# A change to a kernel

A Trainium2 kernel in raw Bass. Each change is traced through the code before it is run; then its result is given, and at the end why.

## The inputs

From the reference program:

~~~python
kernel_name = 'mk_gnn_preln_d4_gnn_r64_4ec2b2'
~~~

The reference program's inputs, by name, type and shape:

~~~text
x: float32 [100000, 32]
src: int32 [25000]
dst: int32 [25000]
edge_attr_16: float32 [25000, 16]
edge_attr_3: float32 [25000, 3]
L0_gnn_mu: float32 [32, 3]
L0_gnn_sigma: float32 [32, 3]
L0_gnn_W: float32 [32, 32]
L0_gnn_b: float32 [32]
L1_gnn_W1: float32 [64, 32, 32]
L1_gnn_R1: float32 [32, 32]
L1_gnn_b1: float32 [32]
L1_gnn_g1: float32 [32]
L1_gnn_be1: float32 [32]
L1_gnn_W2: float32 [64, 32, 32]
L1_gnn_R2: float32 [32, 32]
L1_gnn_b2: float32 [32]
L1_gnn_g2: float32 [32]
L1_gnn_be2: float32 [32]
L1_gnn_W3: float32 [64, 32, 32]
L1_gnn_R3: float32 [32, 32]
L1_gnn_b3: float32 [32]
L1_gnn_g3: float32 [32]
L1_gnn_be3: float32 [32]
L3_gnn_w1a: float32 [48, 96]
L3_gnn_b1a: float32 [96]
L3_gnn_w1b: float32 [96, 96]
L3_gnn_b1b: float32 [96]
L3_gnn_w2a: float32 [128, 48]
L3_gnn_b2a: float32 [48]
L3_gnn_w2b: float32 [48, 32]
L3_gnn_b2b: float32 [32]
~~~

## The kernel

This version passes the check below. Parts that the changes do not touch are left out, as marked.

~~~python
from contextlib import ExitStack
import concourse.bass as bass
from concourse import mybir
F32, BF16, I32 = mybir.dt.float32, mybir.dt.bfloat16, mybir.dt.int32
ACT, ALU, AX = mybir.ActivationFunctionType, mybir.AluOpType, mybir.AxisListType
N, F, E = 100000, 32, 25000
P, Q = 128, 4
BLOCKS = 50
EC = BLOCKS * P
EP = Q * EC
ROWS = EP // P
HR = ROWS // 2
FULL = E // P
REST = E - FULL * P
NB = N // Q // BLOCKS
NP = NB // 4
TW = F + 2
# ... lines 18 to 33 left out
def after(e, sem, n):
    if not isinstance(n, int) or n > 0:
        e.wait_ge(sem, n)
def each_block(e, step):
    for j in (1, 2):
        step(2 * j - 2, 0, j)
        step(2 * j - 1, 1, j)
    with e.Fori(3, BLOCKS // 2 + 1) as j:
        step(2 * j - 2, 0, j)
        step(2 * j - 1, 1, j)
def each_block_ahead(e, head, body):
# ... lines 45 to 58 left out
def staged(e, *stages):
# ... lines 60 to 62 left out
        for lag, step in stages:
# ... lines 64 to 76 left out
def ln_centre(pe, s, n, t, i, g):
    after(pe, s["x" + n], i + 1)
    after(pe, s["h" + n], i)
    pe.matmul(t["cen"], g["centre"], t["x"], start=True, stop=True).then_inc(s["cen" + n], 1)
def ln_square(act, s, n, t, i):
    after(act, s["cen" + n], i + 1)
    act.activation(t["sq"], t["cen"], ACT.Square).then_inc(s["sq" + n], 1)
def ln_mean(pe, s, n, t, i, g):
    after(pe, s["sq" + n], i + 1)
    pe.matmul(t["var"], g["mean"], t["sq"], start=True, stop=True).then_inc(s["var" + n], 1)
def ln_root(act, s, n, t, i, g):
    after(act, s["var" + n], i + 1)
    act.activation(t["sd"], t["var"], ACT.Sqrt, bias=g["V"]["eps"]).then_inc(s["sd" + n], 1)
# ... lines 90 to 97 left out
def sems(c, nc, phase, names):
# ... lines 99 to 111 left out
def tiles(t, i):
    return t[:, :].rearrange("p (q b) -> p q b", q=Q)[:, :, bass.ds(i, 1)].rearrange("p q b -> p (q b)")
def copy(e, out, in_):
    return e.tensor_scalar(out, in_, 0.0, None, ALU.add)
LN = "x cen sq var sd rs h"
def ln_sems(n):
    return " ".join(a + n for a in LN.split())
def ln_tensor(pe, s, n, t, i, g):
    after(pe, s["x" + n], i + 1)
    after(pe, s["h" + n], i)
    pe.matmul(t["cen"], g["centre"], t["x"], start=True, stop=True).then_inc(s["cen" + n], 1)
    after(pe, s["sq" + n], i + 1)
    pe.matmul(t["var"], g["mean"], t["sq"], start=True, stop=True).then_inc(s["var" + n], 1)
def ln_scalar(act, s, n, t, i, g):
    after(act, s["cen" + n], i + 1)
    act.activation(t["sq"], t["cen"], ACT.Square).then_inc(s["sq" + n], 1)
    after(act, s["var" + n], i + 1)
    act.activation(t["sd"], t["var"], ACT.Sqrt, bias=g["V"]["eps"]).then_inc(s["sd" + n], 1)
def ln_vector(dve, s, n, t, i):
    after(dve, s["sd" + n], i + 1)
    dve.reciprocal(t["rs"], t["sd"]).then_inc(s["rs" + n], 1)
    after(dve, s["rs" + n], i + 1)
    dve.scalar_tensor_tensor(t["h"], t["cen"], 0.0, t["rs"], ALU.max, ALU.mult).then_inc(s["h" + n], 1)
def stage_indices(e, s, st, k, j, table, i):
    e.tensor_copy(st[:, k, :], tiles(table, i)).then_inc(s[f"stg{k}"], 1)
    e.wait_ge(s[f"stg{k}"], 1)
    after(e, s[f"stg{k}"], j)
# ... lines 139 to 143 left out
GATHER = "stg0 stg1 got0 got1"
def scan_phase(nc, g, tag, arrays):
    same, first, carry = g["same"], g["first"], g["carry"]
    n = len(arrays)
    with ExitStack() as c:
        s = sems(c, nc, tag, "scan x c copied")
        x = g["sb"](c, tag + "_x", [P, n])
        pc = g["psum"](c, tag + "_pc", [P, n])
# ... lines 152 to 171 left out
def setup(nc, g):
    a, V, BD, sb, psum = g["a"], g["V"], g["BD"], g["sb"], g["psum"]
    same, last, first, MSG, ident = g["same"], g["last"], g["first"], g["MSG"], g["ident"]
    srcflat, sameflat, lastflat = g["srcflat"], g["sameflat"], g["lastflat"]
    HS, HDW = g["HS"], g["HDW"][:, :, :, :].rearrange("p b w c -> p (b w c)")
    with ExitStack() as c:
# ... lines 178 to 188 left out
        et = sb(c, "et", [P, ROWS])
# ... lines 190 to 196 left out
        pw = psum(c, "pw", [P, 2, P])
# ... lines 198 to 225 left out
        def _(e):
# ... lines 227 to 233 left out
            with nc.allow_non_contiguous_dma(reason="one word per tile or feature"):
                before, behind = column(a["dst"][P - 1:FULL * P:P]), column(a["dst"][P:E:P])
# ... lines 236 to 288 left out
        def _(e):
            e.memset(zero[:, :], 0.0).then_inc(s["zero"], 1)
            e.memset(xw[:, :, :, F:F + 1], float(EP)).then_inc(s["wide"], 1)
            e.memset(xw[:, :, :, F + 1:TW], 0.0).then_inc(s["wide"], 1)
# ... lines 293 to 299 left out
        def _(e):
            e.wait_ge(s["const"], 32)
            e.wait_ge(s["lastf"], 3)
            for n, w in enumerate((0, 1, 4)):
                after(e, s["trc"], n)
                for h in range(2):
                    mm = e.transpose(pt[:, h, 0:HR], rf[:, w, h, :], ident[0:HR, 0:HR])
                mm.then_inc(s["tr"], 1)
            e.wait_ge(s["tails"], 32)
            for h, p in ((0, pd), (1, pd2)):
                for d in range(3):
                    mm = e.transpose(p[:, d, 0:HR], p3r[:, h, :].rearrange("r (c d) -> r c d", d=3)[:, :, d], ident[0:HR, 0:HR])
            mm.then_inc(s["p3t"], 1)
            e.wait_ge(s["vec"], 16 * len(placed))
            e.transpose(pw[0:DH, 0, 0:DH], w1b[:, :], ident[0:DH, 0:DH]).then_inc(s["wT"], 1)
            e.wait_ge(s["wTc"], 1)
            e.matmul(pw[0:DH, 1, 0:DI], w1bT[:, :], w2bot[:, :], start=True, stop=True).then_inc(s["wc"], 1)
            e.wait_ge(s["wcc"], 1)
            e.matmul(pw[0:DI, 0, 0:1], w2bot[:, :], b1bc[:, :], start=True, stop=True).then_inc(s["wc"], 1)
        @block.vector
        def _(e):
            e.memset(ri[:, 0], PADROW)
            e.memset(ri[:, 1], N)
            e.memset(hb[:, :, :], N).then_inc(s["clear"], 1)
# ... lines 324 to 340 left out
            e.tensor_scalar(real[:, :, :], rf[:, 1], float(N), None, ALU.is_lt).then_inc(s["lastf"], 1)
# ... lines 342 to 352 left out
            e.tensor_scalar(g["inI"][:, :], g["dstE"][:, :], float(N - 1), None, ALU.min)
            for n, (t, scale, add, far) in enumerate(((g["slotI"], TW // 2, F // 2, SLOTS + 8), (g["outI"], 1, 0, N + 8))):
                e.tensor_scalar(et[:, :], g["dstE"][:, :], float(scale), float(add - far), ALU.mult, ALU.add).then_inc(s["slot"], 1)
                e.wait_ge(s["slot"], 3 * n + 1)
                e.tensor_tensor(et[:, :], et[:, :], g["lastE"][:, :], ALU.mult).then_inc(s["slot"], 1)
                e.wait_ge(s["slot"], 3 * n + 2)
                e.tensor_scalar(t[:, :], et[:, :], float(far), None, ALU.add).then_inc(s["slot"], 1)
# ... lines 360 to 374 left out
            e.tensor_copy(w1bT[:, :], pw[0:DH, 0, 0:DH]).then_inc(s["wTc"], 1)
            e.wait_ge(s["wc"], 1)
            e.tensor_copy(wc[:, :], pw[0:DH, 1, 0:DI]).then_inc(s["wcc"], 1)
            e.wait_ge(s["wc"], 2)
            e.tensor_copy(bcv[:, :], pw[0:DI, 0, 0:1]).then_inc(s["wcc"], 1)
# ... lines 380 to 390 left out
def degrees(nc, g):
    a, sb, psum, MSG, ident = g["a"], g["sb"], g["psum"], g["MSG"], g["ident"]
    scan_phase(nc, g, "cnt", [MSG])
    with ExitStack() as c:
        s = sems(c, nc, "deg", "fix eidx flat rows tr cnt pairs sd rd stg0 stg1 sent0 sent1")
        cr = sb(c, "cr", [HR, 2, P])
        pt = psum(c, "pt", [P, 2, P])
        sd, eidx = sb(c, "sdc", [P, ROWS]), sb(c, "eidx", [P, ROWS])
        pairs = sb(c, "pairs", [P, BLOCKS, Q, 2])
        st, pv = sb(c, "st", [P, 2, Q], I32), sb(c, "pv", [P, 2, Q, 2])
        block = c.enter_context(nc.Block())
        @block.sync
        def _(e):
            e.dma_start(eidx[:, :], a["eidx"]).then_inc(s["eidx"], 16)
            e.wait_ge(s["fix"], 1)
            for q in range(Q):
                e.dma_start(g["cntflat"][q * EC:(q + 1) * EC].rearrange("(o n) -> o n", o=1), MSG[32 * q:32 * q + 1, :]).then_inc(s["flat"], 16)
            e.wait_ge(s["flat"], 16 * Q)
            for h in range(2):
                e.dma_start(cr[:, h, :], g["cntflat"][h * HR * P:(h + 1) * HR * P].rearrange("(r c) -> r c", c=P)).then_inc(s["rows"], 16)
# ... lines 411 to 415 left out
        def _(e):
            e.wait_ge(s["rows"], 32)
            for h in range(2):
                mm = e.transpose(pt[:, h, 0:HR], cr[:, h, :], ident[0:HR, 0:HR])
            mm.then_inc(s["tr"], 1)
        @block.vector
        def _(e):
# ... lines 423 to 427 left out
            e.wait_ge(s["eidx"], 16)
            byblock = pairs[:, :, :, :].rearrange("p b q w -> p w q b")
            e.tensor_copy(byblock[:, 0], eidx[:, :].rearrange("p (q b) -> p q b", q=Q)).then_inc(s["pairs"], 1)
# ... lines 431 to 434 left out
        def _(e):
            slots = g["table"].rearrange("n (h w) -> (n h) w", w=2)
            e.wait_ge(s["pairs"], 2)
            def step(i, k, j):
                after(e, s[f"sent{k}"], 64 * (j - 1))
                e.tensor_copy(pv[:, k], pairs[:, bass.ds(i, 1)].rearrange("p b q w -> p (b q) w")).then_inc(s[f"stg{k}"], 1)
                e.tensor_copy(st[:, k, :], tiles(g["slotI"], i)).then_inc(s[f"stg{k}"], 1)
                e.wait_ge(s[f"stg{k}"], 1)
                after(e, s[f"stg{k}"], 2 * j)
                for q in range(Q):
                    e.indirect_dma_start(slots, bass.IndirectOffsetOnAxis(ap=st[:, k, q:q + 1], axis=0), pv[:, k, q, :], None,
                                         bounds_check=SLOTS - 1, oob_is_err=False).then_inc(s[f"sent{k}"], 16)
            each_block(e, step)
            for k in range(2):
                e.wait_ge(s[f"sent{k}"], 64 * (BLOCKS // 2))
# ... lines 450 to 573 stand in the diff
                after(e, s["sc"], i + 1)
                after(e, s["sum"], i)
# ... lines 576 to 598 stand in the diff
        gx, st = sb(c, "gx", [P, 2, 2, Q, TW]), sb(c, "st", [P, 2, 2, Q], I32)
        gc = sb(c, "gc", [P, 2, Q, F])
        tb, tc = sb(c, "tb", [NP, 2, Q, 4, TW]), sb(c, "tc", [NP, 4, Q, F])
        xe, sqe, sde, he = sb(c, "xe", [P, 2, 2 * P]), sb(c, "sqe", [P, 2 * P]), sb(c, "sde", [P, 2 * P]), sb(c, "he", [P, 2 * P])
        xz, sqz, sdz, hz = sb(c, "xz", [P, 2, NB]), sb(c, "sqz", [P, NB]), sb(c, "sdz", [P, NB]), sb(c, "hz", [P, 2, NB])
        tab = g["table"][0:N, :].rearrange("(q b p n) w -> b p q (n w)", q=Q, b=BLOCKS, p=NP)
        def te(k):
            return {"x": xe[:, k], "cen": cene[:, :], "sq": sqe[:, :], "var": vare[:, :], "sd": sde[:, :], "rs": sde[:, :], "h": he[:, :]}
        def tz(k):
            return {"x": xz[:, k], "cen": cenz[:, :], "sq": sqz[:, :], "var": varz[:, :], "sd": sdz[:, :], "rs": sdz[:, :], "h": hz[:, k]}
        block = c.enter_context(nc.Block())
        @block.gpsimd
        def _(e):
            def step(i, k, j):
                after(e, s["ptr"], i - 1)
                e.tensor_copy(st[:, k, 0, :], tiles(g["srcI"], i)).then_inc(s[f"stg{k}"], 1)
                e.tensor_copy(st[:, k, 1, :], tiles(g["dstI"], i)).then_inc(s[f"stg{k}"], 1)
                e.wait_ge(s[f"stg{k}"], 1)
                after(e, s[f"stg{k}"], 2 * j)
                for w in range(2):
                    for q in range(Q):
                        e.indirect_dma_start(gx[:, k, w, q, :], None, g["table"],
                                             bass.IndirectOffsetOnAxis(ap=st[:, k, w, q:q + 1], axis=0)).then_inc(s[f"got{k}"], 16)
            each_block(e, step)
        @block.sync
        def _(e):
            def load(i, k, j):
                after(e, s["tc"], i - 1)
                e.dma_start(tb[:, k].rearrange("p q n w -> p q (n w)"), tab[bass.ds(i, 1)].rearrange("b p q w -> (b p) q w")).then_inc(s[f"tb{k}"], 16)
            def store(i, k, j):
                after(e, s["xe"], i + 1)
                e.dma_start(g["xsd"][bass.ds(i, 1)].rearrange("b p c -> (b p) c"), xe[:, k]).then_inc(s[f"xs{k}"], 16)
                after(e, s["xz"], i + 1)
# ... lines 632 to 690 stand in the diff
        block = c.enter_context(nc.Block())
        @block.vector
        def _(e):
            e.tensor_scalar(z[:, 0], g["cntS"][:, :], 1.0, None, ALU.max).then_inc(s["m"], 1)
            e.tensor_scalar(z[:, 1], g["cntS"][:, :], 0.5, None, ALU.is_gt).then_inc(s["z"], 1)
            e.wait_ge(s["sd"], 1)
            e.reciprocal(z[:, 0], z[:, 0]).then_inc(s["r"], 1)
            e.wait_ge(s["z"], 1)
            e.wait_ge(s["r"], 1)
            e.tensor_tensor(g["dinvS"][:, :], z[:, 0], z[:, 1], ALU.mult)
# ... lines 701 to 704 left out
def spline(nc, g, l):
    a, V, BD, sb, psum, ident = g["a"], g["V"], g["BD"], g["sb"], g["psum"], g["ident"]
    HS, MSG, basis = g["HS"], g["MSG"], g["basis"]
    with ExitStack() as c:
        s = sems(c, nc, f"sp{l}", "w " + GATHER + " yi0 yi1 yo0 yo1 ex ev lk ey hs hsd t1 t4 cf tt ttc y prod red m mw "
                 "zh zr zv zl zy st ag")
        px, pt = psum(c, "px", [P, P]), psum(c, "ptm", [P, P])
        ptt = psum(c, "ptt", [P, Q, P])
        py = [psum(c, f"py{n}", [P, BANK]) for n in range(2)]
        pm, pz = psum(c, "pm", [P, P]), psum(c, "pz", [P, NB])
        Wl = sb(c, "Wl", [P, 16, F])
        gx, st = sb(c, "gx", [P, 2, Q, F]), sb(c, "st", [P, 2, Q], I32)
# ... lines 717 to 723 left out
        def _(e):
            if l > 1:
                each_block(e, lambda i, k, j: gather(e, s, st, k, j, i, g["ptrI"], g["runs"], gx, s["ex"]))
        @block.sync
        def _(e):
# ... lines 729 to 731 left out
            def load(i, k, j):
                after(e, s["zy"], i - 1)
                e.dma_start(yz[:, k], g["yf"][bass.ds(i + (l - 1) * BLOCKS, 1)].rearrange("b p c -> (b p) c")).then_inc(s[f"yi{k}"], 16)
            def store(i, k, j):
                after(e, s["zy"], i + 1)
                e.dma_start(g["yf"][bass.ds(i + l * BLOCKS, 1)].rearrange("b p c -> (b p) c"), zv[:, k]).then_inc(s[f"yo{k}"], 16)
            staged(e, (0, load), (1, store))
            for k in range(2):
                e.wait_ge(s[f"yo{k}"], 16 * (BLOCKS // 2))
        @block.tensor
        def _(e):
            e.wait_ge(s["w"], 64)
            def dense(i, k, j):
                after(e, s["zh"], i + 1)
                after(e, s["zv"], i)
                e.matmul(pz[:, :], BD[f"R{l}"], yz[:, k], start=True, stop=True).then_inc(s["zr"], 1)
            def sources(i, k, j):
# ... lines 749 to 751 left out
                e.matmul(px[:, :], gx[:, k, :, :], ident, start=False, stop=True).then_inc(s["ex"], 1)
            def rows(i, k, j):
                after(e, s["hs"], i + 1)
                after(e, s["t4"], i)
                e.transpose(pt[:, :], hs[:, :], ident).then_inc(s["t1"], 1)
            def columns(i, k, j):
                after(e, s["t4"], i + 1)
                after(e, s["ttc"], i)
                for q in range(Q):
                    mm = e.transpose(ptt[:, q, :], T4[:, q].rearrange("p k f -> p (k f)"), ident)
                mm.then_inc(s["tt"], 1)
            def product(q):
                def step(i, k, j):
                    if q == 0:
                        after(e, s["ttc"], i + 1)
                    after(e, s["prod"], Q * i + q - 1)
                    e.matmul(py[q % 2][:, :], TT[:, k, q, :], Wl[:, :, :], start=True, stop=True).then_inc(s["y"], 1)
                return step
            def messages(i, k, j):
                after(e, s["red"], Q * (i + 1))
                after(e, s["mw"], i)
                e.transpose(pm[:, :], msg[:, :, :], ident).then_inc(s["m"], 1)
            tile = [(1, product(q)) for q in range(Q)]
            staged(e, tile[0], tile[1], *([(0, sources)] if l > 1 else []), (0, rows), tile[2], (0, columns), tile[3],
                   (0, dense), (1, messages))
        @block.scalar
        def _(e):
# ... lines 779 to 781 left out
            def layer(i, k, j):
                after(e, s["ex"], i + 1)
# ... lines 784 to 790 left out
            def columns(i, k, j):
                after(e, s["tt"], i + 1)
                after(e, s["y"], Q * (i - 1))
                e.copy(TT[:, k], ptt[:, :, :]).then_inc(s["ttc"], 1)
            def dense(i, k, j):
                after(e, s["zr"], i + 1)
                after(e, s["st"], i - 1)
                after(e, s[f"yo{k}"], 16 * (j - 1))
                e.activation(zv[:, k], pz[:, :], ACT.Identity, bias=V[f"b{l}"]).then_inc(s["zv"], 1)
            staged(e, *([(1, layer), (1, states)] if l > 1 else []), (1, columns), (0, norm), (1, dense))
        @block.vector
        def _(e):
# ... lines 803 to 809 left out
            def states(i, k, j):
                if l > 1:
                    after(e, s["hs"], i + 1)
                    copy(e, at(HS, i), hs[:, :]).then_inc(s["hsd"], 1)
                else:
                    after(e, s["t1"], i)
                    copy(e, hs[:, :], at(HS, i)).then_inc(s["hs"], 1)
# ... lines 817 to 829 left out
            def dense(i, k, j):
                if l < 3:
                    after(e, s["zl"], i + 1)
                e.tensor_tensor(zv[:, k], zv[:, k], yz[:, k], ALU.add).then_inc(s["zy"], 1)
            def statistics(i, k, j):
                after(e, s["zy"], i + 1)
                e.bn_stats(g["stats"][:, bass.ds(i, 1), :].rearrange("p b c -> p (b c)"), zv[:, k]).then_inc(s["st"], 1)
            def product(q):
                def step(i, k, j):
# ... lines 839 to 846 left out
            def reduction(q):
                def step(i, k, j):
                    if q == 0:
                        after(e, s["m"], i)
                    after(e, s["prod"], Q * i + q + 1)
                    e.tensor_reduce(msg[:, q, :], prod[:, q % 2].rearrange("p k f -> p f k"), AX.X, ALU.add).then_inc(s["red"], 1)
                return step
            def write(i, k, j):
                after(e, s["m"], i + 1)
                copy(e, at(MSG, i), pm[:, :]).then_inc(s["mw"], 1)
# ... lines 857 to 860 left out
            e.wait_ge(s["st"], BLOCKS)
            e.bn_aggr(g["agg"][:, 0:2], g["stats"][:, :, :].rearrange("p b (t c) -> p (b t) c", c=3)).then_inc(s["ag"], 1)
def run_end(nc, g, l):
    V, BD, sb, psum, ident = g["V"], g["BD"], g["sb"], g["psum"], g["ident"]
    HDW, MSG, agg = g["HDW"], g["MSG"], g["agg"]
    with ExitStack() as c:
        s = sems(c, nc, f"re{l}", "mt t ag r0 r1 x v lk y ym st norm p q f n")
# ... lines 868 to 870 left out
        stats, sums = sb(c, "st2", [P, 2, BLOCKS, 6]), sb(c, "sums", [P, 2, 2])
# ... lines 872 to 876 left out
        def _(e):
            def store(i, k, j):
# ... lines 879 to 885 left out
        def _(e):
            def rows(i, k, j):
                after(e, s["mt"], i + 1)
                after(e, s["ag"], i - 1)
                e.transpose(pt[:, k, 0:P], mt[:, k, :], ident).then_inc(s["t"], 1)
# ... lines 891 to 899 left out
        def _(e):
            def body(i, k, j):
                after(e, s["x"], i + 1)
                after(e, s["y"], i - 1)
                e.activation(v[:, k], px[:, :, :], ACT.Identity, bias=V[f"b{l}"]).then_inc(s["v"], 1)
# ... lines 905 to 969 left out
def hops_start(nc, g):
    V, BD, sb, psum, ident, HS, HDW, MSG = g["V"], g["BD"], g["sb"], g["psum"], g["ident"], g["HS"], g["HDW"], g["MSG"]
    with ExitStack() as c:
# ... lines 973 to 975 left out
        gx, st = sb(c, "gx", [P, 2, Q, F]), sb(c, "st", [P, 2, Q], I32)
# ... lines 977 to 979 left out
        def te(k):
            return {"x": x[:, k], "cen": cen[:, :], "sq": sq[:, :], "var": var[:, :], "sd": sd[:, :], "rs": sd[:, :], "h": h[:, :]}
# ... lines 982 to 986 left out
        def _(e):
            def load(i, k, j):
                after(e, s["xe"], i - 1)
                e.dma_start(xi[:, k], xsd_block(g, i)).then_inc(s[f"xi{k}"], 16)
            def store(i, k, j):
# ... lines 992 to 997 left out
        def _(e):
# ... lines 999 to 1003 left out
            def rows(i, k, j):
                after(e, s["he"], i + 1)
                after(e, s["hm"], i)
                e.transpose(pt[:, :], h[:, 0:P], ident).then_inc(s["t1"], 1)
            def messages(i, k, j):
                after(e, s["hm"], i + 1)
                after(e, s["mw"], i)
                e.transpose(pm[:, :], hm[:, :, :], ident).then_inc(s["m"], 1)
# ... lines 1012 to 1031 left out
        def _(e):
# ... lines 1033 to 1036 left out
            def messages(i, k, j):
                after(e, s["t1"], i + 1)
                after(e, s["m"], i)
                e.tensor_tensor(hm[:, :, :], pt[:, :].rearrange("p (q f) -> p q f", q=Q), bc(tiles(g["dinvS"], i), F), ALU.mult).then_inc(s["hm"], 1)
# ... lines 1041 to 1050 left out
            def keep(i, k, j):
                after(e, s["he"], i + 1)
                copy(e, at(HS, i), h[:, 0:P])
                copy(e, HDW[:, bass.ds(i, 1), 0, :].rearrange("p b c -> p (b c)"), h[:, P:2 * P]).then_inc(s["hc"], 1)
# ... lines 1055 to 1058 left out
def hop_end(nc, g, n):
    sb, psum, ident, HDW, MSG = g["sb"], g["psum"], g["ident"], g["HDW"], g["MSG"]
    with ExitStack() as c:
# ... lines 1062 to 1066 left out
        def _(e):
            def store(i, k, j):
# ... lines 1069 to 1075 left out
        def _(e):
            def rows(i, k, j):
                after(e, s["mt"], i + 1)
                after(e, s["ag"], i - 1)
                e.transpose(pt[:, k, 0:P], mt[:, k], ident).then_inc(s["t"], 1)
# ... lines 1081 to 1086 left out
        def _(e):
# ... lines 1088 to 1090 left out
            def sums(i, k, j):
                after(e, s["t"], i + 1)
                after(e, s[f"r{k}"], 16 * (j - 1))
                after(e, s["x"], i - 1)
                e.tensor_tensor(ag[:, k], pt[:, k, 0:P].rearrange("p (q f) -> p q f", q=Q), bc(tiles(g["dinvD"], i), F), ALU.mult).then_inc(s["ag"], 1)
# ... lines 1096 to 1100 left out
def hop_gather(nc, g, n):
    sb, psum, ident, HS, MSG = g["sb"], g["psum"], g["ident"], g["HS"], g["MSG"]
    with ExitStack() as c:
        s = sems(c, nc, f"hg{n}", GATHER + " t hs hm m mw")
        pt, pm = psum(c, "pt", [P, P]), psum(c, "pm", [P, P])
        gx, st, hm = sb(c, "gx", [P, 2, Q, F]), sb(c, "st", [P, 2, Q], I32), sb(c, "hm", [P, Q, F])
        block = c.enter_context(nc.Block())
        @block.gpsimd
        def _(e):
            def step(i, k, j):
                after(e, s["hm"], i - 1)
                gather(e, s, st, k, j, i, g["ptrI"], g["runs"], gx, s["t"])
            each_block(e, step)
        @block.tensor
        def _(e):
            def step(i, k, j):
                after(e, s[f"got{k}"], 64 * j)
                after(e, s["hs"], i)
                e.transpose(pt[:, :], gx[:, k, :, :], ident).then_inc(s["t"], 1)
                after(e, s["hm"], i + 1)
                after(e, s["mw"], i)
                e.transpose(pm[:, :], hm[:, :, :], ident).then_inc(s["m"], 1)
            each_block(e, step)
        @block.vector
        def _(e):
            def step(i, k, j):
                after(e, s[f"got{k}"], 64 * j)
                after(e, s["m"], i)
                e.tensor_tensor(hm[:, :, :], gx[:, k], bc(tiles(g["dinvS"], i), F), ALU.mult).then_inc(s["hm"], 1)
                after(e, s["t"], i + 1)
                e.tensor_tensor(at(HS, i), pt[:, :], at(HS, i), ALU.add).then_inc(s["hs"], 1)
                after(e, s["m"], i + 1)
                copy(e, at(MSG, i), pm[:, :]).then_inc(s["mw"], 1)
            each_block(e, step)
def dense_end(nc, g):
    V, BD, sb, psum, ident = g["V"], g["BD"], g["sb"], g["psum"], g["ident"]
    with ExitStack() as c:
# ... lines 1138 to 1152 left out
        def _(e):
            def load(i, k, j):
# ... lines 1155 to 1157 left out
            def store(i, k, j):
# ... lines 1159 to 1164 left out
        def _(e):
            def rows(i, k, j):
                after(e, s["o2"], i + 1)
                after(e, s["oc"], i)
                for n in range(4):
                    mm = e.transpose(pt[:, n, :], o[:, n * NP:(n + 1) * NP], ident)
                mm.then_inc(s["ot"], 1)
# ... lines 1172 to 1190 left out
        def _(e):
# ... lines 1192 to 1200 left out
            def rows(i, k, j):
                after(e, s["ot"], i + 1)
                after(e, s[f"oo{k}"], 16 * (j - 1))
                e.copy(ot[:, k].rearrange("p q n f -> p n q f"), pt[:, :, :].rearrange("p n (q f) -> p n q f", q=Q)).then_inc(s["oc"], 1)
# ... lines 1205 to 1222 left out
        def _(e):
            def enter(i, k, j):
                after(e, s[f"xi{k}"], 16 * j)
                after(e, s["y3"], i + 1)
                e.tensor_tensor(y[:, k], xi[:, k], y[:, k], ALU.add).then_inc(s["x1"], 1)
# ... lines 1228 to 1239 left out
def edge_mlp(nc, g):
    V, BD, sb, psum, ident, HS, HDW, MSG = g["V"], g["BD"], g["sb"], g["psum"], g["ident"], g["HS"], g["HDW"], g["MSG"]
    with ExitStack() as c:
# ... lines 1243 to 1246 left out
        gx, st = sb(c, "gx", [P, 2, Q, F]), sb(c, "st", [P, 2, Q], I32)
# ... lines 1248 to 1250 left out
        def te(k):
            return {"x": x[:, k], "cen": cen[:, :], "sq": sq[:, :], "var": var[:, :], "sd": sd[:, :], "rs": sd[:, :], "h": h[:, :]}
# ... lines 1253 to 1257 left out
        def _(e):
            e.wait_ge(s["pad"], 2)
            def load(i, k, j):
# ... lines 1261 to 1265 left out
            def store(i, k, j):
# ... lines 1267 to 1272 left out
        def _(e):
# ... lines 1274 to 1281 left out
            def hidden(i, k, j):
# ... lines 1283 to 1285 left out
                for n in range(3):
                    e.matmul(pj[:, n, :], BD[f"w1x{n}"], h[:, 0:P], start=True, stop=False)
                    mm = e.matmul(pj[:, n, :], BD[f"w1e{n}"], atf[:, :], start=False, stop=True)
                mm.then_inc(s["j"], 1)
            def messages(i, k, j):
                after(e, s["h1"], i + 1)
                after(e, s["mw"], i)
                for w, name in enumerate(("wcA", "wcB")):
                    for n in range(3):
                        mm = e.matmul(pm[:, w, :], BD[f"{name}{n}"], h1[:, n, :], start=(n == 0), stop=(n == 2))
                mm.then_inc(s["m"], 1)
# ... lines 1297 to 1317 left out
        def _(e):
            e.memset(atr[:, :, :, :], 0.0).then_inc(s["pad"], 1)
            e.wait_ge(s["pad"], 1)
            e.memset(atr[:, :, :, DE:DE + 1], 1.0).then_inc(s["pad"], 1)
# ... lines 1322 to 1337 left out
            def keep(i, k, j):
                after(e, s["he"], i + 1)
                copy(e, d(i), h[:, P:2 * P]).then_inc(s["hc"], 1)
            def write(i, k, j):
                after(e, s["m"], i + 1)
                copy(e, at(MSG, i), pm[:, 0, :])
                copy(e, at(HS, i), pm[:, 1, :]).then_inc(s["mw"], 1)
            staged(e, (3, write), (0, sources), (0, residual), (1, states), (1, keep))
def node_mlp(nc, g):
    V, BD, sb, psum, ident, HDW = g["V"], g["BD"], g["sb"], g["psum"], g["ident"], g["HDW"]
    with ExitStack() as c:
        s = sems(c, nc, "nm", "bias xi0 xi1 mt t ag p g0 o ov o2 ot oc stg0 stg1 sent0 sent1")
# ... lines 1350 to 1353 left out
        ot, st, bias = sb(c, "ot", [P, 2, Q, F]), sb(c, "st", [P, 2, Q], I32), sb(c, "bias", [P, 2])
        block = c.enter_context(nc.Block())
        @block.sync
        def _(e):
            def load(i, k, j):
# ... lines 1359 to 1362 left out
        def _(e):
            def step(i, k, j):
                after(e, s["oc"], i + 1)
                after(e, s[f"sent{k}"], 64 * (j - 1))
                stage_indices(e, s, st, k, j, g["outI"], i)
                for q in range(Q):
                    e.indirect_dma_start(g["out"], bass.IndirectOffsetOnAxis(ap=st[:, k, q:q + 1], axis=0), ot[:, k, q, :], None,
                                         bounds_check=N - 1, oob_is_err=False).then_inc(s[f"sent{k}"], 16)
            each_block(e, step)
            for k in range(2):
                e.wait_ge(s[f"sent{k}"], 64 * (BLOCKS // 2))
        @block.tensor
        def _(e):
            def means(i, k, j):
                after(e, s["mt"], 2 * (i + 1))
                after(e, s["ag"], i)
                for w in range(2):
                    mm = e.transpose(pt[:, w, :], mt[:, w, :], ident)
                mm.then_inc(s["t"], 1)
            def hidden(i, k, j):
# ... lines 1383 to 1385 left out
                for w, name in enumerate(("w2aA", "w2aB")):
                    e.matmul(ph[:, w, :], BD[name], d, start=True, stop=False)
                    mm = e.matmul(ph[:, w, :], ag[:, w, :, :], ident, start=False, stop=True)
                mm.then_inc(s["p"], 1)
# ... lines 1390 to 1394 left out
            def rows(i, k, j):
                after(e, s["o2"], i + 1)
                after(e, s["oc"], i)
                e.transpose(pr[:, :], o2[:, :], ident).then_inc(s["ot"], 1)
            staged(e, (1, hidden), (0, means), (2, rows), (1, result))
        @block.scalar
        def _(e):
# ... lines 1402 to 1411 left out
            def rows(i, k, j):
                after(e, s["ot"], i + 1)
                after(e, s[f"sent{k}"], 64 * (j - 1))
                e.copy(ot[:, k], pr[:, :].rearrange("p (q f) -> p q f", q=Q)).then_inc(s["oc"], 1)
            staged(e, (1, hidden), (2, rows), (1, result))
        @block.vector
        def _(e):
# ... lines 1419 to 1424 left out
            def means(i, k, j):
                after(e, s["t"], i + 1)
                after(e, s["p"], i)
                r = tiles(g["rcE"], i)
# ... lines 1429 to 1436 left out
            staged(e, (0, carried), (0, means), (1, result))
def build(nc, a, out):
    top = ExitStack()
    with top:
# ... lines 1441 to 1446 left out
        def sb(c, name, shape, dt=F32):
            return c.enter_context(nc.sbuf_tensor(unique(name), shape, dt))
        def psum(c, name, shape):
            return c.enter_context(nc.psum_tensor(unique(name), shape, F32))
        g = {"a": a, "out": out, "sb": sb, "psum": psum,
             "table": dram("table", [TN, TW]),
             "runs": dram("runs", [EP + P, F]),
             "srcflat": dram("srcflat", [EP]), "cntflat": dram("cntflat", [EP]),
             "sameflat": dram("sameflat", [EP], BF16), "lastflat": dram("lastflat", [EP], BF16),
             "attr3": dram("attr3", [EP, 3]), "attr16": dram("attr16", [EP, DE]),
             "x0f": dram("x0f", [BLOCKS, P, NB]),
             "yf": dram("yf", [4 * BLOCKS, P, NB]),
             "xsd": dram("xsd", [BLOCKS, P, 2 * P])}
        for n in ("same", "last", "first"):
            g[n] = sb(top, n, [P, EC], BF16)
        g["HS"], g["MSG"] = sb(top, "HS", [P, EC]), sb(top, "MSG", [P, EC])
        g["HDW"] = sb(top, "HDW", [P, BLOCKS, 2, P])
# ... lines 1464 to 1466 left out
        for n in ("srcI", "dstI", "inI", "ptrI", "slotI", "outI"):
            g[n] = sb(top, n, [P, ROWS], I32)
        g["consts"] = sb(top, "consts", [P, len(CONSTS), P])
        for j, n in enumerate(CONSTS):
            g[n] = g["consts"][:, j, :]
        g["trashE"], g["carry"] = sb(top, "trashE", [P, Q]), sb(top, "carry", [P, 2])
        g["stats"], g["agg"] = sb(top, "stats", [P, BLOCKS, 6]), sb(top, "agg", [P, 2])
# ... lines 1474 to 1492 left out
        scan_phase(nc, g, "mscan", [g["MSG"], g["HS"]])
        node_mlp(nc, g)
_NAMES = {"x": "x", "src": "src", "dst": "dst", "attr16": "edge_attr_16", "attr3": "edge_attr_3",
          "mu": "L0_gnn_mu", "sg": "L0_gnn_sigma", "b0": "L0_gnn_b"}
_NAMES |= {f"{n}{l}": f"L1_gnn_{n}{l}" for n in ("W", "R", "b", "g", "be") for l in (1, 2, 3)}
_NAMES |= {n: f"L3_gnn_{n}" for n in ("w1a", "b1a", "w1b", "b1b", "w2a", "b2a", "w2b", "b2b")}
def constants():
    import numpy as np
    p, q = np.arange(P)[:, None], np.arange(P)[None, :]
    eye, group = (p == q), (p // F == q // F)
    mean = np.where(group, np.float32(1 / F), np.float32(0))
# ... lines 1504 to 1511 stand in the diff
    from concourse.bass_utils import run_bass_kernel_spmd as run
    nc = bacc.Bacc("TRN2", target_bir_lowering=False, num_devices=1)
    arrays = {n: np.ascontiguousarray(inputs[full]) for n, full in _NAMES.items()}
    arrays["W0T"] = np.ascontiguousarray(np.asarray(inputs["L0_gnn_W"]).T)
    arrays |= constants()
    args = {n: nc.dram_tensor(f"in_{n}", v.shape, mybir.dt.from_np(v.dtype), kind="ExternalInput").ap() for n, v in arrays.items()}
    out = nc.dram_tensor("out_x", (N, F), F32, kind="ExternalOutput").ap()
    build(nc, args, out)
    r = run(nc, [{f"in_{n}": v for n, v in arrays.items()}], core_ids=[0])
    return r.results[0]["out_x"]
~~~

## The check

Each version is built for the chip and then run in the instruction-level simulator with its race detector on. The run must end, and the outputs must be finite and agree with the reference within bounds. A version can fail by a data race, a semaphore race, a deadlock, NaN or inf, wrong values, a read of memory that it has not written, or a refusal by the build. The simulator fills memory that was never written with NaN and refuses most reads of bytes that still belong to an earlier tile.

## Change 1, to the kernel above

~~~diff
--- before.py
+++ after.py
@@ -450,124 +450,146 @@
 def layer0(nc, g):
     a, V, BD, sb, psum, ident = g["a"], g["V"], g["BD"], g["sb"], g["psum"], g["ident"]
     with ExitStack() as c:
-        s = sems(c, nc, "l0", "const " + GATHER + " stf0 stf1 sts0 sts1 sent row0 row1 att0 att1 " + ln_sems("e")
-                 + " xt gau g2 g3 ex m mw mwc sc eq cb ld ld2 ld3 addi sum av pad zi")
+        s = sems(c, nc, "l0", "const " + GATHER + " sts0 sts1 sent row0 row1 att0 att1 " + ln_sems("e")
+                 + " xt gau g2 g3 ex m mw hi r1 mid lo sc eq cb ld0 ld ld2 ld3 addi sum av pad zi")
         xd = psum(c, "xd", [P, P])
         cen, var, pw = psum(c, "cen", [P, P]), psum(c, "var", [P, P]), psum(c, "pw", [P, P])
-        pe_ = psum(c, "pe", [P, Q, F])
-        cols, pos = sb(c, "cols", [P, Q * P]), sb(c, "pos", [P, Q])
+        pe_, pc = psum(c, "pe", [P, Q, 3 * F]), psum(c, "pc", [P, Q])
+        before = sb(c, "before", [P, P])
         gx, st, ss = sb(c, "gx", [P, 2, Q, F]), sb(c, "st", [P, 2, Q], I32), sb(c, "ss", [P, 2, Q], I32)
         x, sq, sd, h, m = (sb(c, n, [P, P]) for n in ("x", "sq", "sd", "h", "m"))
         att, gq, gs = sb(c, "att", [P, 2, P, 3]), sb(c, "gq", [P, 3, P]), sb(c, "gs", [P, P])
-        row, S = sb(c, "row", [P, 2, Q * P]), sb(c, "S", [P, Q, Q * P])
-        junk, sc, cb, ld = sb(c, "junk", [P, Q * P]), sb(c, "sc", [P, Q]), sb(c, "cb", [P, Q]), sb(c, "ld", [P, Q])
-        mw, av, ai = sb(c, "mw", [P, Q, F]), sb(c, "av", [P, 2, Q, TW]), sb(c, "ai", [P, 2, Q], I32)
+        row, S = sb(c, "row", [P, 2, Q * P]), sb(c, "S", [P, Q, Q * P], BF16)
+        one, rest = sb(c, "one", [P, 1], BF16), sb(c, "rest", [P, 1, Q, F])
+        mw3 = sb(c, "mw3", [P, Q, 3, F], BF16)
+        junk, sc, cb, ld = sb(c, "junk", [P, Q, P]), sb(c, "sc", [P, Q]), sb(c, "cb", [P, 2, Q]), sb(c, "ld", [P, Q])
+        av, ai = sb(c, "av", [P, 2, Q, TW]), sb(c, "ai", [P, 2, Q], I32)
         zi = sb(c, "zi", [P, Q], I32)
         t = {"x": x[:, :], "cen": cen[:, :], "sq": sq[:, :], "var": var[:, :], "sd": sd[:, :], "rs": sd[:, :], "h": h[:, :]}
         block = c.enter_context(nc.Block())
         @block.sync
         def _(e):
-            e.dma_start(cols[:, :], a["cols"]).then_inc(s["const"], 16)
-            e.dma_start(pos[:, :], a["pos"]).then_inc(s["const"], 16)
+            e.dma_start(before[:, :], a["before"]).then_inc(s["const"], 16)
             def load(i, k, j):
-                after(e, s["addi"], i - 1)
                 after(e, s["gau"], i - 1)
-                for q in range(Q):
-                    e.dma_start(row[:, k, q * P:(q + 1) * P], g["srcflat"][bass.ds(i * P + q * EC, P)].partition_broadcast(P)).then_inc(s[f"row{k}"], 16)
                 for q in range(Q):
                     e.dma_start(att[32 * q:32 * q + 32, k, :, :].rearrange("p c d -> p (c d)"),
                                 g["attr3"][bass.ds(i * P + q * EC, P), :].rearrange("c d -> (c d)").partition_broadcast(32)).then_inc(s[f"att{k}"], 16)
+                after(e, s["ld"], i - 1)
+                for q in range(Q):
+                    e.dma_start(row[:, k, q * P:(q + 1) * P], g["srcflat"][bass.ds(i * P + q * EC, P)].partition_broadcast(P)).then_inc(s[f"row{k}"], 16)
             each_block(e, load)
         @block.gpsimd
         def _(e):
-            def fetch(i, k, sem, n):
+            lag = 4
+            def fetch(i, k, j):
                 after(e, s["xt"], i - 1)
-                e.tensor_copy(st[:, k, :], tiles(g["inI"], i)).then_inc(sem, 1)
-                e.wait_ge(sem, 1)
-                after(e, sem, n)
+                stage_indices(e, s, st, k, j, g["inI"], i)
                 for q in range(Q):
                     e.indirect_dma_start(gx[:, k, q, :], None, a["x"], bass.IndirectOffsetOnAxis(ap=st[:, k, q:q + 1], axis=0)).then_inc(s[f"got{k}"], 16)
-            def add(i, k, j):
+            def add(i, k, r):
                 after(e, s["sent"], 64 * i)
                 after(e, s["av"], i + 1)
                 after(e, s["addi"], i + 1)
                 e.tensor_tensor(ss[:, k, :], ai[:, k, :], zi[:, :], ALU.add).then_inc(s[f"sts{k}"], 1)
                 e.wait_ge(s[f"sts{k}"], 1)
-                after(e, s[f"sts{k}"], j)
+                after(e, s[f"sts{k}"], r)
                 for q in range(Q):
                     e.indirect_dma_start(g["table"], bass.IndirectOffsetOnAxis(ap=ss[:, k, q:q + 1], axis=0), av[:, k, q, :], None,
                                          compute_op=ALU.add).then_inc(s["sent"], 16)
             e.memset(zi[:, :], 0).then_inc(s["zi"], 1)
+            for k in range(2):
+                e.memset(ss[:, k, :], 0).then_inc(s[f"sts{k}"], lag // 2)
             e.wait_ge(s["zi"], 1)
-            for k in range(2):
-                fetch(k, k, s[f"stf{k}"], 1)
-            for k in range(2):
-                add(k, k, 1)
-                fetch(k + 2, k, s[f"stg{k}"], 1)
-            with e.Fori(2, BLOCKS // 2) as j:
+            for n in range(2 * lag):
+                if n >= lag:
+                    add(n - lag, n % 2, n // 2 + 1)
+                fetch(n, n % 2, n // 2 + 1)
+            with e.Fori(lag + 1, BLOCKS // 2 + 1) as r:
                 for k in range(2):
-                    add(2 * j - 2 + k, k, j)
-                    fetch(2 * j + k, k, s[f"stg{k}"], j)
-            for k in range(2):
-                add(BLOCKS - 2 + k, k, BLOCKS // 2)
+                    add(2 * r - 2 - lag + k, k, r)
+                    fetch(2 * r - 2 + k, k, r)
+            for n in range(BLOCKS, BLOCKS + lag):
+                add(n - lag, n % 2, n // 2 + 1)
             e.wait_ge(s["sent"], 64 * BLOCKS)
         @block.tensor
         def _(e):
-            def head(i, k, j):
+            def enter(i, k, j):
                 after(e, s[f"got{k}"], 64 * j)
                 after(e, s["xe"], i)
                 e.transpose(xd[:, :], gx[:, k, :, :], ident).then_inc(s["xt"], 1)
-                ln_tensor(e, s, "e", t, i, g)
-            def body(i, k, j):
+            def weights(i, k, j):
                 after(e, s["m"], i + 1)
+                after(e, s["lo"], i)
                 e.matmul(pw[:, :], m[:, :], BD["W0"], start=True, stop=True).then_inc(s["mw"], 1)
-                after(e, s["mwc"], i + 1)
+            def sums(i, k, j):
+                after(e, s["lo"], i + 1)
                 after(e, s["eq"], Q * (i + 1))
                 after(e, s["av"], i)
+                after(e, s["cb"], Q * (i + 1))
                 for r in range(Q):
                     for q in range(Q):
-                        mm = e.matmul(pe_[:, r, :], S[:, q, r * P:(r + 1) * P], mw[:, q, :], start=(q == 0), stop=(q == Q - 1))
+                        e.matmul(pe_[:, r, :], S[:, q, r * P:(r + 1) * P], mw3[:, q].rearrange("p w f -> p (w f)"), start=(q == 0), stop=(q == Q - 1))
+                for r in range(1, Q):
+                    for q in range(r):
+                        mm = e.matmul(pc[:, r:r + 1], S[:, q, r * P:(r + 1) * P], one[:, :], start=(q == 0), stop=(q == r - 1))
                 mm.then_inc(s["sum"], 1)
-            each_block_ahead(e, head, body)
+            staged(e, (1, lambda i, k, j: ln_centre(e, s, "e", t, i, g)),
+                   (2, weights),
+                   (0, enter),
+                   (1, lambda i, k, j: ln_mean(e, s, "e", t, i, g)),
+                   (2, sums))
         @block.scalar
         def _(e):
-            def head(i, k, j):
+            def enter(i, k, j):
                 after(e, s["xt"], i + 1)
                 after(e, s["cene"], i)
                 e.copy(x[:, :], xd[:, :]).then_inc(s["xe"], 1)
-                ln_scalar(e, s, "e", t, i, g)
+            def squares(i, k, j):
                 after(e, s[f"att{k}"], 64 * j)
                 after(e, s["g3"], i)
+                after(e, s["ex"], i)
                 for d in range(3):
                     mm = e.activation(gq[:, d, :], att[:, k, :, d], ACT.Square, bias=V[f"mu{d}"], scale=V[f"sg{d}"])
                 mm.then_inc(s["gau"], 1)
+            def gaussian(i, k, j):
                 after(e, s["g3"], i + 1)
+                after(e, s["m"], i)
                 e.activation(gs[:, :], gq[:, 0, :], ACT.Exp, scale=-1.0).then_inc(s["ex"], 1)
-            def body(i, k, j):
+            def weights(i, k, j):
                 after(e, s["mw"], i + 1)
                 after(e, s["sum"], i)
-                e.copy(mw[:, :, :], pw[:, :].rearrange("p (q f) -> p q f", q=Q)).then_inc(s["mwc"], 1)
-                after(e, s["sum"], i + 1)
-                after(e, s["sent"], 64 * (i - 1))
-                e.wait_ge(s["pad"], 1)
-                e.copy(av[:, k, :, 0:F], pe_[:, :, :]).then_inc(s["av"], 1)
-            each_block_ahead(e, head, body)
+                e.copy(mw3[:, :, 0, :], pw[:, :].rearrange("p (q f) -> p q f", q=Q)).then_inc(s["hi"], 1)
+            def middle(i, k, j):
+                after(e, s["r1"], i + 1)
+                e.copy(mw3[:, :, 1, :], rest[:, 0]).then_inc(s["mid"], 1)
+            staged(e, (1, lambda i, k, j: ln_square(e, s, "e", t, i)),
+                   (2, weights),
+                   (0, enter),
+                   (1, gaussian),
+                   (2, middle),
+                   (1, lambda i, k, j: ln_root(e, s, "e", t, i, g)),
+                   (0, squares))
         @block.vector
         def _(e):
             e.memset(av[:, :, :, :], 0.0).then_inc(s["pad"], 1)
-            e.wait_ge(s["const"], 32)
-            def head(i, k, j):
+            e.memset(cb[:, 1, :], 0.0).then_inc(s["pad"], 1)
+            e.memset(one[:, :], 1.0).then_inc(s["pad"], 1)
+            e.wait_ge(s["const"], 16)
+            e.wait_ge(s["pad"], 3)
+            def exponent(i, k, j):
                 after(e, s["gau"], i + 1)
                 after(e, s["ex"], i)
                 e.tensor_tensor(gq[:, 1, :], gq[:, 0, :], gq[:, 1, :], ALU.add).then_inc(s["g2"], 1)
                 after(e, s["g2"], i + 1)
                 e.tensor_tensor(gq[:, 0, :], gq[:, 1, :], gq[:, 2, :], ALU.add).then_inc(s["g3"], 1)
+            def messages(i, k, j):
                 ln_vector(e, s, "e", t, i)
                 after(e, s["ex"], i + 1)
                 after(e, s["he"], i + 1)
                 after(e, s["mw"], i)
                 e.tensor_tensor(m[:, :], h[:, :], gs[:, :], ALU.mult).then_inc(s["m"], 1)
-            def body(i, k, j):
+            def shared(i, k, j):
                 after(e, s["ld3"], i)
                 copy(e, sc[:, :], tiles(g["srcE"], i)).then_inc(s["sc"], 1)
                 after(e, s[f"row{k}"], 64 * j)
@@ -576,23 +598,36 @@
                 for q in range(Q):
                     e.tensor_scalar(S[:, q, :], row[:, k, :], sc[:, q:q + 1], None, ALU.is_equal).then_inc(s["eq"], 1)
                 for q in range(Q):
+                    if q == 0:
+                        after(e, s["ld"], i)
                     after(e, s["eq"], Q * i + q + 1)
-                    e.scalar_tensor_tensor(junk[:, :], cols[:, :], pos[:, q:q + 1], S[:, q, :], ALU.is_lt, ALU.mult,
-                                           accum_out=cb[:, q:q + 1]).then_inc(s["cb"], 1)
-                    after(e, s["cb"], Q * i + q + 1)
-                e.tensor_scalar(ld[:, :], cb[:, :], 0.5, None, ALU.is_lt).then_inc(s["ld"], 1)
+                    e.scalar_tensor_tensor(junk[:, q, :], before[:, :], 1.0, S[:, q, q * P:(q + 1) * P], ALU.mult, ALU.mult,
+                                           accum_out=cb[:, 0, q:q + 1]).then_inc(s["cb"], 1)
+            def split(i, k, j):
+                after(e, s["hi"], i + 1)
+                e.tensor_tensor(rest[:, 0], pw[:, :].rearrange("p (q f) -> p q f", q=Q), mw3[:, :, 0, :], ALU.subtract).then_inc(s["r1"], 1)
+            def last_part(i, k, j):
+                after(e, s["mid"], i + 1)
+                e.tensor_tensor(mw3[:, :, 2, :], rest[:, 0], mw3[:, :, 1, :], ALU.subtract).then_inc(s["lo"], 1)
+            def sums(i, k, j):
+                after(e, s["sum"], i + 1)
+                after(e, s["sent"], 64 * (i - 1))
+                e.tensor_reduce(av[:, k, :, 0:F], pe_[:, :, :].rearrange("p q (w f) -> p q f w", w=3), AX.X, ALU.add).then_inc(s["av"], 1)
+                e.tensor_tensor(cb[:, 1, 1:Q], pc[:, 1:Q], cb[:, 0, 1:Q], ALU.add).then_inc(s["ld0"], 1)
+                e.tensor_copy(cb[:, 1, 0:1], cb[:, 0, 0:1]).then_inc(s["ld0"], 1)
                 e.tensor_tensor(sc[:, :], sc[:, :], g["trashE"][:, :], ALU.subtract).then_inc(s["ld2"], 1)
+                after(e, s["ld0"], 2 * (i + 1))
+                e.tensor_scalar(ld[:, :], cb[:, 1, :], 0.5, None, ALU.is_lt).then_inc(s["ld"], 1)
                 after(e, s["ld"], i + 1)
                 after(e, s["ld2"], i + 1)
                 e.tensor_tensor(ld[:, :], sc[:, :], ld[:, :], ALU.mult).then_inc(s["ld3"], 1)
                 after(e, s["ld3"], i + 1)
-                after(e, s["sent"], 64 * (i - 1))
                 e.tensor_tensor(ai[:, k, :], ld[:, :], g["trashE"][:, :], ALU.add).then_inc(s["addi"], 1)
-            each_block_ahead(e, head, body)
+            staged(e, (3, sums), (2, split), (2, shared), (2, last_part), (1, exponent), (1, messages))
 def place(nc, g):
     V, sb, psum, ident, HS, HDW = g["V"], g["sb"], g["psum"], g["ident"], g["HS"], g["HDW"]
     with ExitStack() as c:
-        s = sems(c, nc, "pl", GATHER + " stgd0 stgd1 tb0 tb1 xs0 xs1 xo0 xo1 yo0 yo1 et zt tc gc ptr hc " + ln_sems("e") + " " + ln_sems("z"))
+        s = sems(c, nc, "pl", GATHER + " tb0 tb1 xs0 xs1 xo0 xo1 yo0 yo1 et zt tc gc ptr hc " + ln_sems("e") + " " + ln_sems("z"))
         pxe, pxz = psum(c, "pxe", [P, 2, P]), psum(c, "pxz", [P, NB])
         cene, vare = psum(c, "cene", [P, 2 * P]), psum(c, "vare", [P, 2 * P])
         cenz, varz = psum(c, "cenz", [P, NB]), psum(c, "varz", [P, NB])
@@ -632,59 +667,73 @@
                 e.dma_start(g["x0f"][bass.ds(i, 1)].rearrange("b p c -> (b p) c"), xz[:, k]).then_inc(s[f"xo{k}"], 16)
                 after(e, s["hz"], i + 1)
                 e.dma_start(g["yf"][bass.ds(i, 1)].rearrange("b p c -> (b p) c"), hz[:, k]).then_inc(s[f"yo{k}"], 16)
-            each_block_ahead(e, load, store)
+            staged(e, (0, load), (1, store))
             for k in range(2):
                 for n in ("xs", "xo", "yo"):
                     e.wait_ge(s[f"{n}{k}"], 16 * (BLOCKS // 2))
         @block.tensor
         def _(e):
-            def step(i, k, j):
+            def dense(i, k, j):
                 after(e, s["tc"], i + 1)
                 after(e, s["xz"], i)
                 for n in range(4):
                     mm = e.transpose(pxz[:, n * NP:(n + 1) * NP], tc[:, n, :, :], ident[0:NP, 0:NP])
                 mm.then_inc(s["zt"], 1)
-                ln_tensor(e, s, "z", tz(k), i, g)
+            def edges(i, k, j):
                 after(e, s["gc"], i + 1)
                 after(e, s["xe"], i)
                 for w in range(2):
                     mm = e.transpose(pxe[:, w, :], gc[:, w, :, :], ident)
                 mm.then_inc(s["et"], 1)
-                ln_tensor(e, s, "e", te(k), i, g)
-            each_block(e, step)
+            staged(e, (1, lambda i, k, j: ln_centre(e, s, "e", te(k), i, g)),
+                   (1, lambda i, k, j: ln_centre(e, s, "z", tz(k), i, g)),
+                   (0, dense),
+                   (1, lambda i, k, j: ln_mean(e, s, "e", te(k), i, g)),
+                   (0, edges),
+                   (1, lambda i, k, j: ln_mean(e, s, "z", tz(k), i, g)))
         @block.scalar
         def _(e):
-            def step(i, k, j):
+            def rows(i, k, j):
                 after(e, s[f"tb{k}"], 16 * j)
                 after(e, s["zt"], i)
                 e.copy(tc[:, :, :, :], tb[:, k, :, :, 0:F].rearrange("p q n f -> p n q f")).then_inc(s["tc"], 1)
+            def dense(i, k, j):
                 after(e, s["zt"], i + 1)
                 after(e, s[f"xo{k}"], 16 * (j - 1))
                 after(e, s["cenz"], i - 1)
                 e.activation(xz[:, k], pxz[:, :], ACT.Identity, bias=V["b0"]).then_inc(s["xz"], 1)
-                ln_scalar(e, s, "z", tz(k), i, g)
+            def edges(i, k, j):
                 after(e, s["et"], i + 1)
                 after(e, s[f"xs{k}"], 16 * (j - 1))
                 e.activation(xe[:, k].rearrange("p (w c) -> p w c", w=2), pxe[:, :, :], ACT.Identity, bias=V["b0"]).then_inc(s["xe"], 1)
-                ln_scalar(e, s, "e", te(k), i, g)
-            each_block(e, step)
+            staged(e, (0, rows),
+                   (1, lambda i, k, j: ln_square(e, s, "e", te(k), i)),
+                   (1, lambda i, k, j: ln_square(e, s, "z", tz(k), i)),
+                   (0, dense),
+                   (1, lambda i, k, j: ln_root(e, s, "e", te(k), i, g)),
+                   (0, edges),
+                   (1, lambda i, k, j: ln_root(e, s, "z", tz(k), i, g)))
         @block.vector
         def _(e):
-            def step(i, k, j):
+            def take(i, k, j):
                 after(e, s[f"got{k}"], 128 * j)
                 after(e, s["et"], i)
                 e.tensor_copy(gc[:, :, :, :], gx[:, k, :, :, 0:F]).then_inc(s["gc"], 1)
-                after(e, s[f"yo{k}"], 16 * (j - 1))
-                ln_vector(e, s, "z", tz(k), i)
+            def pointers(i, k, j):
                 copy(e, tiles(g["ptrI"], i), gx[:, k, 0, :, F])
                 after(e, s["gc"], i + 1)
                 copy(e, tiles(g["cntS"], i), gx[:, k, 0, :, F + 1]).then_inc(s["ptr"], 1)
+            def dense(i, k, j):
+                after(e, s[f"yo{k}"], 16 * (j - 1))
+                ln_vector(e, s, "z", tz(k), i)
+            def edges(i, k, j):
                 after(e, s["hc"], i)
                 ln_vector(e, s, "e", te(k), i)
+            def keep(i, k, j):
                 after(e, s["he"], i + 1)
                 copy(e, at(HS, i), he[:, 0:P])
                 copy(e, HDW[:, bass.ds(i, 1)].rearrange("p b w c -> p (b w) c"), bc_first(he[:, P:2 * P], 2)).then_inc(s["hc"], 1)
-            each_block(e, step)
+            staged(e, (0, take), (0, pointers), (1, edges), (1, keep), (1, dense))
     with ExitStack() as c:
         s = sems(c, nc, "ds", "m z sd r")
         z = sb(c, "z", [P, 2, ROWS])
@@ -1504,8 +1553,7 @@
     consts = np.stack([eye, eye - mean, mean, p % F == q % F, q == p + F], axis=1).astype(np.float32)
     pos = (np.arange(Q)[None, :] * P + p).astype(np.float32)
     eidx = (np.arange(ROWS)[None, :] * P + p).astype(np.float32)
-    cols = np.ascontiguousarray(np.broadcast_to(np.arange(Q * P, dtype=np.float32), (P, Q * P)))
-    return {"consts": consts, "pos": pos, "trash": pos + np.float32(N), "eidx": eidx, "cols": cols}
+    return {"consts": consts, "trash": pos + np.float32(N), "eidx": eidx, "before": (q < p).astype(np.float32)}
 def kernel(**inputs):
     import numpy as np
     import concourse.bacc as bacc
~~~

### Trace

1. Hunks in order.
- `layer0` allocations: `pe_` grows to [P,4,96], new PSUM `pc` [P,4], `S` becomes BF16, new `before`, `one`, `rest`, `mw3`; `cb` becomes [P,2,Q]; semaphores `hi r1 mid lo ld0` added, `stf0 stf1 mwc` dropped.
- Sync: `att` loads wait on `gau`, `row` loads on `ld` instead of `addi`.
- GpSimd: `fetch` uses `stage_indices`, `add` trails by `lag = 4`, `sts{k}` preloaded by a memset with increment 2.
- Tensor, scalar, vector: bodies cut into `staged` steps; three-part bf16 split of `pw`; `av` now comes from a vector reduce.
- `place`: `stgd` semaphores dropped, all engines but GpSimd moved to `staged`.
- `constants`: `cols`, `pos` replaced by `before`.

2. `staged` is left out (lines 60 to 76). Its uses show `(lag, step)` pairs; below, round n runs each listed step on block n−lag.

3. Space and operands. `pe_` takes 4·96·4 = 1536 bytes, inside one 2 KiB bank. `layer0` has six PSUM tensors for eight banks. `S` halves from 8192 to 4096 bytes and `cols` (2048) goes, against additions near 1800, so SBUF shrinks. Both operands of the new matmuls are bf16. Every vector instruction has at most one PSUM input: `split` reads `pw`, `sums` reads `pe_`, then `pc`. `before`, `one` and `cb[:, 1]` are written before `const >= 16` and `pad >= 3` pass on the vector engine. The tensor engine reads `one` after `lo`, which vector raises past those waits. `pc[:, 0]` is never written and never read.

4. GpSimd counts. `sts{k}` starts at 2. At n=4, `add(0, 0, 3)` raises it to 3 and waits for 3. At n=7, `add(3, 1, 4)` brings `sts1` to 4. The loop runs r=5..25: r=5 gives add(4), fetch(8); r=25 gives add(44), add(45), fetch(48), fetch(49). The tail n=50..53 adds blocks 46..49 with r=26,26,27,27; each slot has 25 adds, and 2+25=27 agrees. Does the memset of `ss[:, k]` race with the first add's write? That write is issued without a wait on `sts`; both cover the same partitions, so each Q7 core serves its own 16 in queue order. How the detector rates this write-after-write is not printed, so it stays a possibility.

5. Deadlock in `layer0`? GpSimd round n does add(n−4), needing `av`, `addi` ≥ n−3 from vector `sums(n−4)` in vector round n−1. That needs tensor `sums(n−4)` of round n−2, whose `enter(n−2)` needs fetch(n−2), issued two rounds back. Vector round n, `shared(n−2)`, waits `sum >= n−2` (tensor round n−1) and `ld3 >= n−2`, raised by `sums(n−3)` at the head of the same round. Tensor round n: `weights(n−2)` needs `m` and `lo` from vector round n−1; `ln_mean(n−1)` needs the first scalar step; `sums(n−2)` needs `lo`, `eq`, `cb` from the first four vector steps, which need `hi` and `mid`, scalar steps 2 and 5. Scalar step 4, `gaussian(n−1)`, needs `g3 >= n`.

6. Who raises `g3` to n? `exponent(n−1)`, listed `(1, exponent)`: the fifth vector step of round n. The vector order is `(3, sums), (2, split), (2, shared), (2, last_part), (1, exponent)`. The scalar order is `ln_square, weights, enter, (1, gaussian), (2, middle), ln_root, squares`. Are these two orders compatible?

7. Run by hand.
- Round 0: scalar `enter(0)`, `squares(0)` give `gau` = 1. Vector has nothing.
- Round 1: scalar `gaussian(0)` waits `g3 >= 1`. Vector has no lag-2 steps yet, so `exponent(0)` runs first and raises `g3` to 1. `ex` becomes 1, `messages(0)` gives `m` = 1, `squares(1)` gives `gau` = 2.
- Round 2, scalar: `ln_square(1)`, `weights(0)` (`hi` = 1), `enter(2)`, then `gaussian(1)` with `after(e, s["g3"], i + 1)`, that is `g3 >= 2`. `middle(0)`, the only source of `mid`, stands behind it.
- Round 2, vector: `split(0)` gives `r1` = 1, `shared(0)` runs, then `last_part(0)` with `after(e, s["mid"], i + 1)`, that is `mid >= 1`. `exponent(1)`, the only source of `g3` = 2, stands behind it.

Scalar blocks at `g3 >= 2` with `g3` = 1; vector blocks at `mid >= 1` with `mid` = 0. Each engine runs one instruction stream in order, so neither passes its wait. This also corrects step 5, whose chain through scalar step 5 does not complete.

8. Does the cycle depend on the reading of `staged`? The visible `for lag, step in stages` walks the list in order. The passing `node_mlp` fixes the direction: `(0, means)` feeds `(1, hidden)`, then `(2, rows)`, so larger lag means an older block. Within a round scalar has lag-1 `gaussian` before lag-2 `middle`, and vector has lag-2 `last_part` before lag-1 `exponent`; any common shift of rounds keeps this pairing. The cycle gaussian(i+1) → exponent(i+1) → last_part(i) → middle(i) → gaussian(i+1) closes at i=0 on every schedule.

9. Races before the stall. Only blocks 0 to about 4 are touched.
- `gq`: `squares(1)` waits `g3 >= 1` and `ex >= 1`, after both readers of block 0.
- `pw` bank: scalar reads it in `weights(0)`, vector in `split(0)` only after `hi >= 1`; `weights(1)` on tensor waits `lo >= 1`.
- `row[:, 0]`: reloaded for block 2 after `ld >= 1`, never reached.
- `att[:, 0]`: block 2 loads after `gau >= 1`, raised by the last of three in-order activations.
- `gx[:, 0]`, `st[:, 0]`: fetch(2) waits `xt >= 1`, which followed `got0 >= 64`.
- `cen`: `ln_centre(1)` waits `he >= 1`; `x` is rewritten by `enter(2)` after `cene >= 2`.
- `sq`: `ln_square(1)` follows `cene >= 2`, hence `he >= 1`, hence `ln_mean(0)`.
- `ss`: the first add waits `av >= 1`, which needs `sum >= 1`; tensor `sums(0)` needs `lo >= 1`, so the access of step 4 is never issued.

10. `place`, briefly. Scalar `edges` lacks a wait on `cene` before writing `xe[:, k]`; `xe >= ` ordering comes through `et >= i+1`, since tensor `edges(i)` follows `ln_centre(i−1)` and `ln_centre(i−2)` in matmul order. The order of phases in `build` is left out; `place` reads the `table` that `layer0` fills, so it lies beyond the stall.

11. Weighing. The scalar and vector cycle of step 7 is certain and is met in round 2 of `layer0`. No race was found among the accesses ahead of it, the `ss` question and all numerical questions lie behind it, and the printed operands give no ground for a refusal. The forecast is a deadlock with `g3` at 1 and `mid` at 0.

Verdict before the run: it deadlocks (chance of passing: 3 in 100).

### Result

The version deadlocked.

~~~text
DeadlockException: Deadlock detected!
simulate(): machine quiescent with 6 timeline(s) still parked — deadlock:
  Core 0: DVE waits for ACT, ACT waits for DVE.
  The program has branches, so an instruction said to be still to come may never run.
  Core 0: DVE is stuck at I-1888 (TensorTensor, kernel.py:611): l0_mid (Sem184) is 0 and must be >= 1. ACT I-1698 (TensorCopy, kernel.py:565) would add 1, but comes 3 instructions after I-1695, where ACT is stuck; 7 more instructions would add to it.
  Core 0: ACT is stuck at I-1695 (EventSemaphore, just before kernel.py:558): l0_g3 (Sem178) is 1 and must be >= 2. DVE I-1893 (TensorTensor, kernel.py:585) would add 1, but comes 3 instructions after I-1888, where DVE is stuck; 8 more instructions would add to it.
  Core 0: PL is stuck at I-1035 (EventSemaphore, just before kernel.py:494): l0_av (Sem195) is 0 and must be >= 1. DVE I-1903 (TensorReduce, kernel.py:615) would add 1, but comes 8 instructions after I-1888, where DVE is stuck; 9 more instructions would add to it.
  Core 0: SP is stuck at I-853 (DMACopy, kernel.py:480): l0_ld (Sem190) is 0 and must be >= 1. DVE I-1908 (TensorScalarPtr, kernel.py:620) would add 1, but comes 12 instructions after I-1888, where DVE is stuck; 9 more instructions would add to it.
  Core 0: PE is stuck at I-1366 (EventSemaphore, just before kernel.py:532): l0_lo (Sem185) is 0 and must be >= 1. DVE I-1888 (TensorTensor, kernel.py:611) would add 1, but DVE is stuck at it; 9 more instructions would add to it.
~~~

## Trying a fix

Step 7 of the trace found this: scalar `gaussian(1)` is the ACT wait for `l0_g3` >= 2 at 1, and vector `last_part(0)` is the DVE wait for `l0_mid` >= 1 at 0. PL, SP and PE wait behind DVE. The repair puts `exponent` ahead of `last_part`.

~~~diff
--- before.py
+++ after.py
@@ -624,5 +624,5 @@
                 after(e, s["ld3"], i + 1)
                 e.tensor_tensor(ai[:, k, :], ld[:, :], g["trashE"][:, :], ALU.add).then_inc(s["addi"], 1)
-            staged(e, (3, sums), (2, split), (2, shared), (2, last_part), (1, exponent), (1, messages))
+            staged(e, (3, sums), (2, split), (2, shared), (1, exponent), (2, last_part), (1, messages))
 def place(nc, g):
     V, sb, psum, ident, HS, HDW = g["V"], g["sb"], g["psum"], g["ident"], g["HS"], g["HDW"]
~~~

`exponent(1)` needs only `gau` >= 2 and `ex` >= 1, both raised in scalar round 1, so `g3` reaches 2, `gaussian(1)` passes and `middle(0)` raises `mid`. Walking the other layer0 waits and those of `place` finds no second cycle. Buffers and counts are unchanged. The risk left is what the stall hid, the numerical bounds included. They weigh moderately. Chance of passing: 82 in 100.

The patched version passed the check.

The run confirms that `exponent` ahead of `last_part` removes the cycle, and that the numerical bounds do not fail the check. It does not confirm a chip, where the patched version was not run. The patch cures the fault and keeps every wait and the whole change. It gives up no overlap: `last_part` of a block now stands behind the next block's `exponent`, but its `mid` already needed that step, since `middle` stands behind the `gaussian` that waits for it.

## Why change 1 failed

The deciding rule is that a wait blocks everything behind it in its engine's stream, so two engines that wait on each other must list their steps in compatible orders. The two orders come from the code; the Trainium skill, "PSUM — Partial Sum Buffer", states that the ScalarE and VectorE queues are strict FIFO. Before the change, the printed lines of the vector `body` had no wait on a scalar step: there was no `mid`. The failing version would hang a chip too (not run), since the cycle holds on every schedule.

The trace in hindsight. Step 7 decided it. Step 9's "Only blocks 0 to about 4 are touched" is wider than the stall allows: `enter(3)` stands behind tensor `sums(0)`, so `xt` stops at 3; fetch(4) needs only 3 but is never reached, because add(0), which precedes it, blocks on `av`. The last fetch is therefore block 3. Steps 2 and 8 inferred `staged` from its uses, the body being left out; the stall and the pass agree with that reading. Step 10 also rested on left-out lines. The `ss` memset of step 4 stands unchanged in the patched version and drew no report there.

To carry over. When a loop body is cut into lagged stages listed per engine, write out one round in which every lag is active, for all engines that wait on one another. Follow each wait to the step that raises it, and from there to the steps ahead of it in its engine's stream and to their waits. No such chain, counting only the waits that stand ahead of the raising instruction, may lead back to the wait where it began.
